# A change to a kernel

A Trainium2 kernel in Tile. Each change is traced through the code before it is run; then its result is given, and at the end why.

## The kernel

This version passes the check below. Parts that the changes do not touch are left out, as marked.

~~~python
from contextlib import ExitStack
import concourse.bass as bass
import concourse.tile as tile
from concourse import mybir
from concourse.masks import make_identity
from concourse._compat import with_exitstack
F32 = mybir.dt.float32
I32 = mybir.dt.int32
U32 = mybir.dt.uint32
AF = mybir.ActivationFunctionType
ALU = mybir.AluOpType
AX = mybir.AxisListType
P = 128
# ... lines 14 to 34 left out
):
    nc = tc.nc
    B, N, D = x.shape
    J = ctx_in.shape[1]
    H = fside.shape[1]
    INNER = wq.shape[1]
    DH = INNER // H
    E, _, FF = wg.shape
    C = D // P
    NP = H // 2
    TOK = B * N
    TB = 512
    NS = TB // P
    NG = TOK // TB
    GPB = N // TB
    NF = FF // P
    FT = FF - NF * P
    HJ = H * J
    JA = 64
    JR = J - JA
    NR = 2
    HR = H // NR
    KC = NP + NR
    W = 16
    N2 = NP // 2
    NA = KC * P
    DE = D + E
    HB = TB // J
    banks = [(h, min(HB, H - h)) for h in range(0, H, HB)]
    assert banks[-1][1] * J + E <= TB
    assert N2 == 4
    assert FT == 64 and DH == 64 and C == 2 and JR <= W and H * W == NR * P and B * W == JA
# ... lines 67 to 70 left out
    FLEX = (E + 1) // 2
    NONE = (HMAX - 4 * NPAIR) // 2 - FLEX
    RARE = 1
    ROWS = E * TOK + (NONE + 1) * P
    G_EARLY = NG - 4
    EARLY = 6
    assert E * (2 * P - 1) + 2 * P * (EARLY - 1) < 2 * G_EARLY * TB
    x_v = x.flatten_outer_dims().rearrange("(g p s) d -> g p s d", p=P, s=NS)
    out_r = out.flatten_outer_dims()
    out_v = out_r.rearrange("(g p s) d -> g p s d", p=P, s=NS)
    ctx.enter_context(tc.manual_schedule())
# ... lines 82 to 87 stand in the diff
    eps_t = const.tile([P, 1], F32, name="eps_t")
    nc.vector.memset(eps_t, EPS)
    ones = const.tile([P, P], F32, name="ones")
    nc.vector.memset(ones, 1.0)
    seen = const.tile([P, E], F32, name="seen")
    nc.vector.memset(seen, 0.0)
    tab = ctx.enter_context(tc.tile_pool(name="tab", bufs=1))
    ps_mm = ctx.enter_context(tc.tile_pool(name="ps_mm", bufs=5, space=bass.MemoryType.PSUM))
    ps_sc = ctx.enter_context(tc.tile_pool(name="ps_sc", bufs=1, space=bass.MemoryType.PSUM))
    assert len(banks) == 3
    stat = ctx.enter_context(tc.tile_pool(name="stat", bufs=4))
    halves = [ExitStack() for _ in range(2)]
    ctx.enter_context(halves[1])
    attention = ctx.enter_context(ExitStack())
    BH = B // 2
    def mm_tile(name):
        return ps_mm.tile([P, TB], F32, tag="mm", name=name)
    turn_of = [0]
    def bank_tile(name):
        turn_of[0] = (turn_of[0] + 1) % 8
        if turn_of[0] < 5:
            return mm_tile(name)
        k = turn_of[0] - 5
        return ps_sc.tile([P, TB], F32, tag=f"sc{k}", name=name)
    def evict(k, dst, src):
        if k % 2:
            nc.vector.tensor_copy(dst, src)
        else:
            nc.scalar.copy(dst, src)
    g_half, u_half = {}, {}
    for i in (1, 0):
        apool = halves[i].enter_context(tc.tile_pool(name=f"apool{i}", bufs=1))
        g_half[i] = apool.tile([P, BH, C, HJ + E], F32, name=f"g{i}")
        u_half[i] = apool.tile([P, BH, KC, DE], F32, name=f"u{i}")
    g_sb = [g_half[b // BH][:, b % BH] for b in range(B)]
    u_sb = [u_half[b // BH][:, b % BH] for b in range(B)]
# ... lines 124 to 126 left out
    def warm(ks):
        for k in ks:
            nc.tensor.matmul(
                bank_tile(f"warm{k}")[:, :D], idle[:, :P], idle, start=True, stop=True
# ... lines 131 to 137 left out
    def moments(src, n, name):
        k = src.shape[1]
        st = stat.tile([P, k, 6], F32, tag="bn", name=f"bn_{name}")
        mv = stat.tile([P, k, 2], F32, tag="mv", name=f"mv_{name}")
        for i in range(k):
            nc.vector.bn_stats(st[:n, i, :], src[:n, i, :])
        for i in range(k):
            nc.vector.bn_aggr(mv[:n, i, :], st[:n, i, :])
        return mv
    pools = {}
    zs, an_of = [], []
    def open_attention():
        for name, bufs in (("xpool", 3), ("qpool", 2), ("rpool", 2)):
# ... lines 151 to 157 stand in the diff
            nc.gpsimd.memset(an[:, H * JA :], 0.0)
    xg = {}
    def load_x(g):
        xg[g] = pools["xpool"].tile([P, NS, D], F32, tag="x", name=f"x{g}")
        nc.sync.dma_start(out=xg[g], in_=x_v[g])
    zscale, zstats = {}, {}
    def query_stats(g, s):
        if g not in zstats:
            zstats[g] = stat.tile([P, NS, 6], F32, tag="bnq", name=f"bn_q{g}", bufs=2)
        return nc.vector.bn_stats(zstats[g][:, s, :], xg[g][:, s, :])
    def query_variance(g):
        st = zstats.pop(g)
        mv = stat.tile([P, NS, 2], F32, tag="mvq", name=f"mv_q{g}", bufs=2)
        for s in range(NS):
            nc.vector.bn_aggr(mv[:, s, :], st[:, s, :])
        var = stat.tile([P, NS], F32, tag="qvar", name=f"qvar{g}")
        nc.vector.tensor_scalar(var, mv[:, :, 1], 1.0 + EPS, EPS * EPS, ALU.mult, ALU.add)
        zscale[g] = [mv, var]
    def query_root(g):
        sd = stat.tile([P, NS], F32, tag="qsd", name=f"qsd{g}")
        nc.scalar.activation(sd, zscale[g][1], AF.Sqrt)
        zscale[g].append(sd)
    def query_scale(g):
        mv, _, sd = zscale[g]
# ... lines 182 to 188 stand in the diff
        nc.vector.tensor_scalar(
            zs[i % 2][:, : D - 1], xg[g][:, s, : D - 1], mv[:, s, 0:1], r[:, s : s + 1],
            ALU.subtract, ALU.mult,
        )
    def query_turn(i):
        z = zs[i % 2]
        pz = mm_tile(f"pz{i}")
        for c in range(C):
            nc.tensor.transpose(pz[:, c * P : (c + 1) * P], z[:, c * P : (c + 1) * P], ident)
        zT = zTs[i] = pools["qpool"].tile([P, C, P], F32, tag="zT", name=f"zT{i}")
        nc.scalar.copy(zT.rearrange("p c t -> p (c t)"), pz[:, : C * P])
    def scores(i, k):
        zT = zTs[i]
        h, n = banks[k]
        if k == 0:
            nmx[i] = stat.tile([P, H], F32, tag="mx", name=f"mx{i}")
        psc = pscs[k] = ps_sc.tile([P, TB], F32, tag=f"sc{k}", name=f"psc{i}_{k}")
        w = n * J + (E if h + n == H else 0)
        for c in range(C):
            nc.tensor.matmul(
                psc[:, :w], zT[:, c, :], g_sb[i // NS // GPB][:, c, h * J : h * J + w],
                start=(c == 0), stop=(c == C - 1),
            )
        nc.vector.tensor_reduce(
            nmx[i][:, h : h + n], psc[:, : n * J].rearrange("p (h j) -> p h j", h=n), AX.X,
            ALU.max, negate=True,
        )
    def exponentials(i, k):
# ... lines 217 to 226 stand in the diff
        if s == 0:
            lgs[g] = pools["rpool"].tile([P, NS, E], F32, tag="lg", name=f"lg{g}")
        n = banks[-1][1] * J
        nc.scalar.activation(
            lgs[g][:, s, :], pscs[len(banks) - 1][:, n : n + E], AF.Copy,
# ... lines 232 to 243 stand in the diff
        )
        nc.vector.tensor_tensor(
# ... lines 246 to 275 stand in the diff
        po = pos.pop(i)
        nc.vector.tensor_tensor(xg[g][:, s, :], po[:, :D], xg[g][:, s, :], ALU.add)
        nc.vector.tensor_tensor(lgs[g][:, s, :], po[:, D:DE], lgs[g][:, s, :], ALU.add)
    def residual_stats(i):
        g, s = divmod(i, NS)
        if s == 0:
            fstats[g] = stat.tile([P, NS, 6], F32, tag="bnf", name=f"bn_f{g}", bufs=2)
        nc.vector.bn_stats(fstats[g][:, s, :], xg[g][:, s, :])
    vsides = ExitStack()
    vside = vsides.enter_context(tc.tile_pool(name="vside", bufs=1))
    with ExitStack() as kvs:
        kside = kvs.enter_context(tc.tile_pool(name="kside", bufs=1))
# ... lines 288 to 300 left out
        wo_sb = vside.tile([P, NP, DE], F32, name="wo_sb")
# ... lines 302 to 304 left out
        for i in range(2):
            at = slice(i * BH, (i + 1) * BH)
            nc.sync.dma_start(out=cx[:J, at], in_=ctx_in[at].rearrange("b j d -> j b d"))
# ... lines 308 to 318 left out
        fill = kside.tile([P, ROWS * 2 // P], I32, name="fill")
        nc.gpsimd.memset(fill, NOWHERE)
        nc.gpsimd.dma_start(out=list_d.rearrange("(p n) t -> p (n t)", p=P), in_=fill)
# ... lines 322 to 330 left out
        nc.scalar.activation(csd[:J], cmv[:J, :, 1], AF.Sqrt, bias=eps_t[:J])
# ... lines 332 to 334 left out
        pc = bank_tile("pc")
        for c in range(C):
            nc.tensor.transpose(
                pc[:, 2 * c : 2 * c + 2], crows[:, c * P : (c + 1) * P], ident[:2, :2]
# ... lines 339 to 369 left out
        for b in range(B):
# ... lines 371 to 375 left out
            else:
                nc.scalar.activation(
                    cn[:J, b, :], cx[:J, b, :], AF.Identity,
                    bias=cm[:J, b : b + 1], scale=cr[:J, b : b + 1],
# ... lines 380 to 384 left out
        for c in range(C):
# ... lines 386 to 395 left out
            else:
                nc.scalar.activation(
                    cT[:, c, :], pt[:, : B * J], AF.Identity,
                    bias=cwb[:, c, 1:2], scale=cwb[:, c, 0:1],
# ... lines 400 to 498 left out
        before = const.tile([P, P], F32, name="before")
# ... lines 500 to 532 left out
        for n in range(NP):
# ... lines 534 to 539 left out
            for c in range(C):
                for t in range(2):
# ... lines 542 to 549 left out
                    at = slice(h * J, (h + 1) * J)
# ... lines 551 to 579 left out
        def turn_wo(k, c):
            pt = bank_tile(f"pwo{k}_{c}")
            for q in range(TB // P):
                nc.tensor.transpose(
                    pt[:, q * P : (q + 1) * P], wo_sb[:, k + q, c * P : (c + 1) * P], ident
                )
            evict(c, woT[:, c, k * P : k * P + TB], pt)
        def wo_logits():
            pl = bank_tile("pwl")
            for c in range(C):
                for i in range(2):
                    nc.tensor.matmul(
                        pl[i * WC : (i + 1) * WC, :], wc_all[:, c, :],
                        woT[:, c, i * TB : (i + 1) * TB], start=(c == 0), stop=(c == C - 1),
                    )
            nc.scalar.copy(wl, pl[: 2 * WC, :])
        def turn_logits():
            pt = bank_tile("pwlt")
            for q in range(QB):
                nc.tensor.transpose(
                    pt[:, q * 2 * WC : (q + 1) * 2 * WC], wl[:, q * P : (q + 1) * P],
                    ident[: 2 * WC, : 2 * WC],
                )
            nc.vector.tensor_copy(
                wo_sb[:, :, D:].rearrange("p (i q) e -> p i q e", i=2),
                pt[:, : QB * 2 * WC].rearrange("p (q i e) -> p i q e", q=QB, i=2)[:, :, :, :E],
            )
        def context_values(k):
            n = k // 2 + k % 2 * N2
            pv = bank_tile(f"pv{n}")
            for c in range(C):
                nc.tensor.matmul(
                    pv[:, : B * J], wv_sb[:, c, n * P : (n + 1) * P], cT[:, c, :],
                    start=(c == 0), stop=(c == C - 1),
                )
            src = pv[:, : B * J].rearrange("p (b j) -> p b j", b=B)
            evict(k, vals[:, n], src[:, :, 0:JA])
            evict(k, vrem[:, n, :, :JR], src[:, :, JA:J])
        def quarters_of(n, name, left, new):
            pus = [new(f"{name}_{t}") for t in range(2)]
            for k in range(2):
                for t, pu in enumerate(pus):
                    half = slice(64 * t, 64 * t + 64)
                    nc.tensor.matmul(
                        pu[64 * k : 64 * k + 64, :DE], left(n + k * N2)[half],
# ... lines 625 to 627 left out
        def first_keys(b, n, new):
            pus = quarters_of(n, f"pu{b}_{n}", lambda m: vals[:, m, b, :], new)
            for t, pu in enumerate(pus):
                evict(t, u_sb[b][:, 2 * n + t, :], pu[:, :DE])
        def other_keys(n):
            pus = quarters_of(
                n, f"pur{n}", lambda m: vrem[:, m].rearrange("p b w -> p (b w)"), bank_tile
            )
            for t, pu in enumerate(pus):
                evict(t, urem[:, 2 * n + t, :], pu[:, :DE])
        def other_keys_placed(b):
            for k in range(2):
                for q in range(2 * N2 // NR):
                    at = (2 * q + k) * W
                    nc.sync.dma_start(
                        out=u_sb[b][at : at + JR, NP:, :],
                        in_=urem[64 * k + b * W : 64 * k + b * W + JR].rearrange(
# ... lines 645 to 693 stand in the diff
            tc.add_manual_dep(
                i.ins, other.ins.name,
                mybir.DependencyInfo(mybir.DependencyClass.Sync, mybir.DependencyReason.DATA),
                reason=reason,
            )
    PRODUCT = "product"
    wide = [P, NS, E]
    routed = {}
    def small(g, name, shape=(P, NS), dt=F32):
        return pools["rpool"].tile(list(shape), dt, tag=f"r_{name}", name=f"r_{name}{g}")
    def over(t):
        return t.unsqueeze(2).to_broadcast(wide)
    def residual(g):
        nc.sync.dma_start(out=out_v[g], in_=xg[g])
        mv = stat.tile([P, NS, 2], F32, tag="mvf", name=f"mv_f{g}", bufs=2)
        st = fstats.pop(g)
# ... lines 710 to 712 left out
    def root(g):
        sd = routed[g]["sd"] = small(g, "sd")
        nc.scalar.activation(sd, routed[g]["mv"][:, :, 1], AF.Sqrt, bias=eps_t)
    def logits(g):
# ... lines 717 to 719 left out
        lg = lgs.pop(g)
# ... lines 721 to 723 left out
        yield v.tensor_reduce(mx, lg, AX.X, ALU.max)
# ... lines 725 to 727 left out
    def normalised(g):
        y = pools["rpool"].tile([P, NS, D], F32, tag="y", name=f"y{g}", bufs=1)
# ... lines 730 to 736 left out
    def choices(g):
        v = nc.vector
        pb = routed[g]["pb"]
        sm, rs = small(g, "sm"), small(g, "rs")
        yield v.tensor_reduce(sm, pb, AX.X, ALU.add)
        yield v.reciprocal(rs, sm)
        yield v.tensor_tensor(pb, pb, over(rs), ALU.mult)
        m, o = [small(g, "m0"), small(g, "m1")], [small(g, "o0", wide), small(g, "o1", wide)]
        rest, top = small(g, "rest", wide), small(g, "top")
        for k, left in enumerate((pb, rest)):
            if k:
                yield v.scalar_tensor_tensor(rest, o[0], -2.0, pb, ALU.mult, ALU.add)
            yield v.tensor_reduce(m[k], left, AX.X, ALU.max)
            yield v.tensor_tensor(o[k], left, over(m[k]), ALU.is_equal)
            yield v.tensor_tensor(o[k], o[k], rank, ALU.mult)
            yield v.tensor_reduce(top, o[k], AX.X, ALU.max)
            yield v.tensor_tensor(o[k], o[k], over(top), ALU.is_equal)
        both, rb = small(g, "both"), small(g, "rb")
        yield v.tensor_tensor(both, m[0], m[1], ALU.add)
        yield v.reciprocal(rb, both)
        sel = small(g, "sel", wide)
        yield v.tensor_tensor(sel, o[0], o[1], ALU.add)
# ... lines 759 to 772 left out
    def ranks(g):
        pp = routed[g]["pp"] = mm_tile(f"pp{g}")
        sel, cums = routed[g]["sel"], routed[g]["cums"]
        nc.tensor.matmul(
            pp[:, : NS * E], before, sel.rearrange("p s e -> p (s e)"), start=True, stop=False
        )
        nc.tensor.matmul(
            pp[:, : NS * E], ones, cums.rearrange("p s e -> p (s e)"), start=False, stop=True
        )
    def places(g):
        v = nc.vector
        o, pp, entries = (routed[g][k] for k in ("o", "pp", "entries"))
        at = small(g, "at", wide)
        yield v.tensor_tensor(
            at, pp[:, : NS * E].rearrange("p (s e) -> p s e", s=NS), base, ALU.add
        )
        for k in range(2):
            yield v.tensor_tensor(o[k], o[k], at, ALU.mult)
            place, place_i = small(g, f"pl{k}"), small(g, f"pli{k}", (P, NS), I32)
            yield v.tensor_reduce(place, o[k], AX.X, ALU.add)
            yield v.tensor_copy(place_i, place)
            for s in range(NS):
                i = nc.gpsimd.indirect_dma_start(
                    out=list_d[:, :],
                    out_offset=bass.IndirectOffsetOnAxis(ap=place_i[:, s : s + 1], axis=0),
                    in_=entries[k].bitcast(I32)[:, s, :], in_offset=None,
                    bounds_check=E * TOK - 1, oob_is_err=False,
                )
                for other in sent:
                    tc.declare_no_dep(i.ins, other.ins, reason="other places of the lists")
                sent.append(i)
# ... lines 804 to 811 left out
    tabs = {}
    def place(name, src, n, step, size, shift=None, halves=False):
# ... lines 814 to 841 left out
        at = tab.tile([P, n], F32, name=f"{name}_at")
# ... lines 843 to 852 left out
        if halves:
            two = at.rearrange("p (m h) -> p m h", h=2)
            n //= 2
            at = tab.tile([P, n], F32, name=f"{name}_both")
# ... lines 857 to 860 left out
        tabs[name] = (ei, ai)
# ... lines 862 to 868 left out
    def early_blocks():
        v = nc.vector
        yield from count_of("early")
        full = row("full")
        ends = steps.rearrange(by_pair, t=4)[:, :, 1:, 0]
        begun = tab.tile(list(ends.shape), F32, name="early_begun")
        yield v.tensor_tensor(
            begun, ends, tabs["early_count"].unsqueeze(2).to_broadcast(list(ends.shape)), ALU.is_le
        )
        yield v.tensor_reduce(full, begun, AX.X, ALU.add)
        yield from place("early", full, EARLY, P, TOK // 2)
        yield from within("early", full, EARLY, taken)
    def late_blocks():
        v = nc.vector
        yield from count_of("late")
        rows = {n: row(n) for n in ("pairs", "used", "units", "alone", "halves")}
        pairs, used, units, alone, half = rows.values()
        begun = steps
        yield v.tensor_tensor(
            begun, steps, tabs["late_count"].unsqueeze(2).to_broadcast([P, E, NU]), ALU.is_lt
        )
        yield v.tensor_reduce(pairs, begun.rearrange(by_pair, t=4)[:, :, :, 3], AX.X, ALU.add)
        yield v.tensor_tensor(pairs, pairs, taken, ALU.subtract)
        yield from place("pair", pairs, NPAIR - EARLY, P, TOK // 2, taken)
        yield from within("pair", pairs, NPAIR - EARLY, used)
        yield v.tensor_tensor(used, used, taken, ALU.add)
        yield v.tensor_scalar(used, used, 2.0, None, ALU.mult)
        yield v.tensor_reduce(units, begun.rearrange(by_unit, t=2)[:, :, :, 1], AX.X, ALU.add)
        yield v.tensor_tensor(units, units, used, ALU.subtract)
        yield from place("one", units, NONE, P, TOK, used)
        yield from within("one", units, NONE, alone)
        yield v.tensor_tensor(used, used, alone, ALU.add)
        yield v.tensor_scalar(used, used, 2.0, None, ALU.mult)
        yield v.tensor_reduce(half, begun, AX.X, ALU.add)
        yield v.tensor_tensor(half, half, used, ALU.subtract)
        yield from place("flex", half, 2 * FLEX, U, TOK, used, halves=True)
        total = tab.tile([P, 1], I32, name="flex_total")
        yield v.tensor_copy(total, tabs["flex_ends"][:, E - 1 : E])
        tabs["flex_total"] = total
    LEAD = 2
    NB_W, NB_Y = LEAD + 2, LEAD + 1
    TS = 2 * P
# ... lines 911 to 913 left out
    blocks = [(2, i, "early") for i in range(EARLY)]
    made = {"one": 0, "flex": 0}
    for i in range(NPAIR - EARLY):
        blocks.append((2, i, "pair"))
        if i < NPAIR - EARLY - LAST_PAIRS:
            kind = "flex" if i % 3 == 1 and made["flex"] < FLEX - RARE else "one"
            blocks.append((1, made[kind], kind))
            made[kind] += 1
    assert made == {"one": NONE, "flex": FLEX - RARE} and RARE == 1 and LAST_PAIRS > 3
    NBLK = len(blocks)
    blocks.append((1, FLEX - RARE, "flex"))
    lists = {1: list_d[:, :], 2: list_d.rearrange("(r h) t -> r (h t)", h=2)}
    wgus, downs, xTs, cos = {}, {}, {}, {}
    hids, wds, yins, ids = [], [], [], []
    late = {}
    def of(tiles, j):
        return tiles[j % len(tiles)] if j < NBLK else late[id(tiles)]
    def open_late():
        attention.close()
        pool = ctx.enter_context(tc.tile_pool(name="late", bufs=1, side="right"))
        for key, shape, name in (
            ("w2", [P, C, 2 * FF], "w2"), ("d2", [P, NF + 1, D], "d2"),
# ... lines 936 to 939 left out
        ):
            late[key] = pool.tile(shape, F32, name=name)
        for t in (late["d2"], late[id(wds)]):
            nc.gpsimd.memset(t[0:64, NF, :], 0.0)
        for key in (id(yins), "co"):
            nc.gpsimd.memset(late[key], 0.0)
    def open_experts():
        for name, bufs in (("wpool", LEAD + 1), ("fpool", 1), ("spool", 2)):
            pools[name] = ctx.enter_context(tc.tile_pool(name=name, bufs=bufs))
        f = pools["fpool"]
        hids.extend(f.tile([P, NF + 1, TS], F32, name=f"hid{i}") for i in range(2))
        wds.extend(f.tile([P, NF + 1, D], F32, name=f"wd{i}") for i in range(NB_W))
        yins.extend(f.tile([P, 2, D], F32, name=f"yin{i}") for i in range(NB_Y))
        ids.extend(f.tile([P, b[0], 2], I32, name=f"ids{j}") for j, b in enumerate(blocks))
        for t in hids + wds:
# ... lines 955 to 961 stand in the diff
        )
        two = kind == "flex"
# ... lines 964 to 982 stand in the diff
        )
# ... lines 984 to 989 stand in the diff
            out=dst, out_offset=None, in_=src,
            in_offset=bass.IndirectOffsetOnAxis(ap=offsets, axis=0), **kw,
        )
    def tokens(j):
        nh, i, kind = blocks[j]
        got = gather(
            ids[j].rearrange("p h t -> p (h t)"), lists[nh], tabs[kind][1][:, i : i + 1]
        )
        if j in (0, EARLY):
            after(got, sent, "all places of the lists")
    def inputs(j):
        for h in range(blocks[j][0]):
            bound = TOK if j >= EARLY else G_EARLY * TB
            gather(of(yins, j)[:, h, :], y_d[:bound, :], ids[j][:, h, 0:1], bound)
    def turned_tile(j):
        xT = xTs[j] = late["xT"] if j >= NBLK else pools["spool"].tile(
# ... lines 1006 to 1012 stand in the diff
            for q in range(0, P, Q):
                yield nc.vector.transpose(
                    xT[q : q + Q].rearrange("p c (h t) -> p h c t", t=P)[:, :nh, :, a : a + Q],
                    of(yins, j)[a : a + Q].rearrange("p h (c d) -> p h c d", d=P)[
                        :, :nh, :, q : q + Q
                    ],
                )
    def turn(j):
        nh, xT = blocks[j][0], turned_tile(j)
        px = ps_sc.tile([P, TB], F32, tag="sc0", name=f"px{j}").rearrange("p (c t) -> p c t", c=C)
        for c in range(C):
            for h in range(nh):
                nc.tensor.transpose(
                    px[:, c, h * P : (h + 1) * P], of(yins, j)[:, h, c * P : (c + 1) * P], ident
                )
        nc.scalar.copy(xT[:, :, : nh * P], px[:, :, : nh * P])
    UP = [FF + FB + f * P for f in range(FA // P)] + [FF + FT + f * P for f in range(NF - FA // P)]
    def hidden_pair(j, also={}, upcoming=iter(())):
        (w,), xT, hid = wgus.pop(j), xTs.pop(j), hids[j % 2]
        for f in range(NF + 1):
            pg = mm_tile(f"pg{j}_{f}").rearrange("p (g t) -> p g t", g=2)
            for g, at in enumerate((f * P, UP[f]) if f < NF else (f * P,)):
                for c in range(C):
                    nc.tensor.matmul(
                        pg[:, g, :], w[:, c, at : at + P], xT[:, c, :],
                        start=(c == 0), stop=(c == C - 1),
                    )
            sl = pools["spool"].tile([P, TS], F32, tag="sl", name=f"sl{j}_{f}")
            if f < NF:
                nc.scalar.activation(sl, pg[:, 0, :], AF.Silu)
                nc.vector.tensor_tensor(hid[:, f, :], pg[:, 1, :], sl, ALU.mult)
            else:
                nc.scalar.activation(sl[64:128, :], pg[0:64, 0, :], AF.Silu)
                nc.vector.tensor_tensor(
                    hid[64:128, NF, :], pg[64:128, 0, :], sl[64:128, :], ALU.mult
                )
            pump()
            if f > 1:
                advance(upcoming, 4)
            for fn in also.get(f, ()):
                fn()
# ... lines 1054 to 1057 left out
    def hidden_one(j, upcoming=iter(())):
        ws, xT = wgus.pop(j), xTs.pop(j)
        hs = hss[j] = late["hs"] if j >= NBLK else pools["spool"].tile(
            [P, FF], F32, tag="hs", name=f"hs{j}", bufs=1
        )
        pgs = {}
        for k, (at, n) in (("g", (0, FA)), ("u", (FF + FB, FA)), ("b", (FA, 2 * FB))):
            pgs[k] = mm_tile(f"ps{k}{j}")
            for c in range(C):
                for w, rows in zip(ws, lanes(ws)):
                    nc.tensor.matmul(
                        pgs[k][rows, :n], xT[:, c, rows], w[:, c, at : at + n],
# ... lines 1070 to 1072 left out
        advance(upcoming, 8)
# ... lines 1074 to 1081 left out
    def hidden_turn(j):
        hs, hid = hss.pop(j), of(hids, j)
        for k in range(0, NF + 1, 3):
            ph = mm_tile(f"ph{j}_{k}")
            for q in range(3):
                at = min((k + q) * P, FF - P)
                nc.tensor.transpose(ph[:, q * P : (q + 1) * P], hs[:, at : at + P], ident)
# ... lines 1089 to 1091 left out
            else:
                nc.scalar.copy(hid[:, k : k + 3, :P], src)
    def down(j):
        ds, hid, nh = downs.pop(j), of(hids, j), blocks[j][0]
        co = cos[j] = late["co"] if j >= NBLK else pools["spool"].tile(
            [P, 2, D], F32, tag="co", name=f"co{j}", bufs=3
        )
        for h in range(nh):
            po = down_tile(j, h)
            for f in range(NF + 1):
                for d, rows in zip(ds, lanes(ds)):
                    at = slice(h * P + rows.start, h * P + rows.stop)
                    nc.tensor.matmul(
                        po[rows, :D], hid[:, f, at], d[:, f, :], start=(f == 0), stop=(f == NF)
                    )
            nc.vector.tensor_scalar(
                co[:, h, :], po[:, :D], ids[j].bitcast(F32)[:, h, 1:2], None, ALU.mult
            )
    def down_tile(j, h):
        po_next[0] = 3 - po_next[0]
        return ps_sc.tile([P, TB], F32, tag=f"sc{po_next[0]}", name=f"po{j}_{h}")
    def split(j):
        if blocks[j][2] != "flex":
            return
        alone[j] = pools["fpool"].tile([P, 2], I32, name=f"alone{j}")
        for h, off in enumerate((nowhere[1], nowhere[0])):
            nc.vector.tensor_scalar(alone[j][:, h : h + 1], ids[j][:, 0, 0:1], off, None, ALU.add)
# ... lines 1119 to 1124 left out
    def adding(j, rows):
        sent = []
        for h in range(blocks[j][0]):
            i = nc.gpsimd.indirect_dma_start(
                out=out_r, out_offset=bass.IndirectOffsetOnAxis(ap=rows_of(j, h, rows), axis=0),
                in_=cos[j][:, h, :], in_offset=None, bounds_check=TOK - 1, oob_is_err=False,
                compute_op=ALU.add,
# ... lines 1132 to 1134 left out
            sent.append(i)
    STEP, HOLD = 6, 3
    rest, held = [], [0]
    def pump():
# ... lines 1139 to 1141 left out
        for _ in range(STEP if rest else 0):
            got = next(rest[0], None)
            if got is None:
                rest.pop(0)
                if not rest:
                    fetch()
                return
            if got is PRODUCT:
# ... lines 1150 to 1156 stand in the diff
            ("inputs", inputs, LEAD), ("tokens", tokens, LEAD + 2),
        ):
            if name == "inputs":
                while ahead["tokens"] < min(now[0] + LEAD + 1, end):
# ... lines 1161 to 1167 stand in the diff
    def late_ready():
        return "flex_total" in tabs
    def advance(what, n=None):
        for _ in range(n) if n is not None else iter(int, 1):
            if next(what, None) is None:
                return True
        return False
    def routing(g):
        yield from residual(g)
        root(g)
        yield from logits(g)
        exponential(g)
        yield from normalised(g)
        yield from choices(g)
        yield from listed(g)
    def listed(g):
        yield PRODUCT
# ... lines 1185 to 1244 stand in the diff
                advance(residual(q))
                root(q)
            if g + 1 < NG:
                query_root(g + 1)
# ... lines 1249 to 1257 stand in the diff
                advance(normalised(q))
            if g + 2 < NG:
                load_x(g + 2)
        if early is not None:
# ... lines 1262 to 1283 stand in the diff
    for j in range(LAST):
        now[0] = j
        if j == EARLY:
            assert not rest
            open_late()
        fetch()
        if j == EARLY + 1:
            count = nc.values_load(
                tabs["flex_total"][0:1, 0:1], min_val=0, max_val=2 * FLEX
            )
        if j == RARE_AT - 1:
            tokens(NBLK)
            inputs(NBLK)
        if j == RARE_AT:
            weights(NBLK)
# ... lines 1299 to 1305 stand in the diff
            turn(j + 1)
        advance(upcoming)
        if j:
            split(j + 1)
            down(j - 1)
            for r in rounds_of(j - 1):
                adding(*r)
        if blocks[j][0] == 1:
            hidden_turn(j)
        if j == RARE_AT:
            split(NBLK)
            with tc.If(count > 2 * (FLEX - RARE)):
                turn(NBLK)
# ... lines 1319 to 1322 left out
        elif j > RARE_AT and rare:
            adding(*rare.pop(0))
    assert not rare
    hidden_pair(LAST, {1: [lambda: down(LAST - 1), lambda: adding(*rounds_of(LAST - 1)[0])]})
# ... lines 1327 to 1335 left out
def kernel(**inputs):
# ... lines 1337 to 1343 left out
    for name in _INS:
        a = _np.ascontiguousarray(inputs[name])
        arrays[f"in_{name}_dram"] = a
        args.append(nc.dram_tensor(f"in_{name}_dram", a.shape, _mybir.dt.from_np(a.dtype), kind="ExternalInput").ap())
    for i, (shape, dtype) in enumerate(_OUTS):
        dt = _mybir.dt.from_np(_np.dtype(dtype))
        args.append(nc.dram_tensor(f"out_{i}_dram", shape, dt, kind="ExternalOutput").ap())
# ... lines 1351 to 1355 left out
~~~

## The check

Each version is built for the chip and then run in the instruction-level simulator with its race detector on. The run must end, and the outputs must be finite and agree with the reference within bounds. A version can fail by a data race, a semaphore race, a deadlock, NaN or inf, wrong values, a read of memory that it has not written, or a refusal by the build. The simulator fills memory that was never written with NaN and refuses most reads of bytes that still belong to an earlier tile. Tile gives a tile its slot at its first write; tiles of one tag take their slots in the order in which the code first writes them, while other ready work may be reordered; a deadlock over slots is found when the kernel is built.

## Change 1, to the kernel above

~~~diff
--- before.py
+++ after.py
@@ -82,6 +82,7 @@
     const = ctx.enter_context(tc.tile_pool(name="const", bufs=1))
     dram = ctx.enter_context(tc.tile_pool(name="dram", bufs=1, space=bass.MemoryType.DRAM))
     y_d = dram.tile([TOK, D], F32, name="y_d")
+    a_d = [dram.tile([P, NA], F32, name=f"a_d{i}") for i in range(2)]
     list_d = dram.tile([ROWS, 2], I32, name="list_d")
     ident = const.tile([P, P], F32, name="ident")
     make_identity(nc, ident)
@@ -151,7 +152,7 @@
             pools[name] = attention.enter_context(tc.tile_pool(name=name, bufs=bufs, side="right"))
         q = pools["qpool"]
         zs.extend(q.tile([P, D], F32, name=f"z{i}", bufs=1) for i in range(2))
-        an_of.extend(q.tile([P, NA], F32, name=f"an{i}", bufs=1) for i in range(2))
+        an_of.append(q.tile([P, NA], F32, name="an", bufs=1))
         for z in zs:
             nc.gpsimd.memset(z[:, D - 1 : D], 1.0)
         for an in an_of:
@@ -182,7 +183,7 @@
         r = stat.tile([P, NS], F32, tag="qr", name=f"qr{g}")
         nc.vector.reciprocal(r, sd)
         zscale[g] = (mv, r, sd)
-    zTs, exs, ans, lgs, aTs, nmx, fstats, pscs = {}, {}, {}, {}, {}, {}, {}, {}
+    zTs, exs, sms, lgs, aTs, nmx, fstats, pscs = {}, {}, {}, {}, {}, {}, {}, {}
     def query(i):
         g, s = divmod(i, NS)
         mv, r, _ = zscale[g]
@@ -217,10 +218,11 @@
         h, n = banks[k]
         if k == 0:
             exs[i] = pools["qpool"].tile([P, H, J], F32, tag="ex", name=f"ex{i}")
+            sms[i] = stat.tile([P, H], F32, tag="sm", name=f"sm{i}")
         for q in range(n):
             nc.scalar.activation(
                 exs[i][:, h + q, :], pscs[k][:, q * J : (q + 1) * J], AF.Exp,
-                bias=nmx[i][:, h + q : h + q + 1],
+                bias=nmx[i][:, h + q : h + q + 1], accum_out=sms[i][:, h + q : h + q + 1],
             )
     def queries_logits(i):
         g, s = divmod(i, NS)
@@ -232,12 +234,10 @@
             scale=zscale[g][2][:, s : s + 1],
         )
     def attention_weights(i):
-        ex = exs.pop(i)
-        sm = stat.tile([P, H], F32, tag="sm", name=f"sm{i}")
-        nc.vector.tensor_reduce(sm, ex, AX.X, ALU.add)
+        ex, sm = exs.pop(i), sms.pop(i)
         rs = stat.tile([P, H], F32, tag="rs", name=f"rs{i}")
         nc.vector.reciprocal(rs, sm)
-        an = ans[i] = an_of[i % 2]
+        an = an_of[0]
         nc.vector.tensor_tensor(
             an[:, : H * JA].rearrange("p (h j) -> p h j", h=H), ex[:, :, 0:JA],
             rs.unsqueeze(2).to_broadcast([P, H, JA]), ALU.mult,
@@ -246,30 +246,27 @@
             an[:, H * JA :].rearrange("p (h w) -> p h w", w=W)[:, :, :JR], ex[:, :, JA:J],
             rs.unsqueeze(2).to_broadcast([P, H, JR]), ALU.mult,
         )
-    TURNS = [(k, min(4, KC - k)) for k in range(0, KC, 4)]
-    pas = {}
+    Q = 32
+    NQ = P // Q
     def weights_turn(i):
-        for k, m in TURNS:
-            pa = pas[k] = mm_tile(f"pa{i}_{k}")
-            for q in range(m):
-                nc.tensor.transpose(
-                    pa[:, q * P : (q + 1) * P], ans[i][:, (k + q) * P : (k + q + 1) * P], ident
-                )
-    def weights_copy(i, t):
-        if t == 0:
-            aTs[i] = pools["qpool"].tile([P, KC, P], F32, tag="aT", name=f"aT{i}")
-        k, m = TURNS[t]
-        nc.scalar.copy(
-            aTs[i][:, k : k + m, :].rearrange("p k t -> p (k t)"), pas[k][:, : m * P]
-        )
+        turned = pools["qpool"].tile([P, NQ, Q, KC], F32, tag="anT", name=f"anT{i}", bufs=1)
+        nc.vector.transpose(
+            turned.rearrange("p q t k -> p q k t"), an_of[0].rearrange("p (k q t) -> p q k t", q=NQ, t=Q)
+        )
+        aT = aTs[i] = pools["qpool"].tile([P, NQ, Q * KC], F32, tag="aT", name=f"aT{i}")
+        there = a_d[i % 2]
+        nc.sync.dma_start(out=there, in_=turned.rearrange("p q t k -> p (q t k)"))
+        by_key = there.rearrange("(a i) (q m) -> q i a m", i=Q, q=NQ)
+        for q in range(NQ):
+            nc.sync.dma_start(out=aT[q * Q : (q + 1) * Q], in_=by_key[q])
     pos = {}
     def values(i):
         b = i // NS // GPB
-        aT = aTs.pop(i)
+        aT = aTs.pop(i).rearrange("p a (t k) -> p (a t) k", k=KC)
         po = pos[i] = mm_tile(f"po{i}")
         for n in range(KC):
             nc.tensor.matmul(
-                po[:, :DE], aT[:, n, :], u_sb[b][:, n, :], start=(n == 0), stop=(n == KC - 1)
+                po[:, :DE], aT[:, :, n], u_sb[b][:, n, :], start=(n == 0), stop=(n == KC - 1)
             )
     def attended(i):
         g, s = divmod(i, NS)
@@ -645,49 +642,49 @@
                             "p (r q) d -> p r q d", r=NR
                         )[:, :, q, :],
                     )
-        EARLY_V = 5
-        QB = TB // P
-        for n in range(EARLY_V):
-            if n < 2:
-                for c in range(C):
-                    turn_wo(n * QB, c)
-            elif n == 3:
-                wo_logits()
-            context_values(n)
-            if n == 3:
-                for q in range(NS):
-                    query_stats(0, q)
-                query_variance(0)
-                query_root(0)
-                query_scale(0)
-        turn_logits()
         def fill(*what, new=mm_tile):
             for b, n in what:
                 first_keys(b, n, new)
-        context_values(EARLY_V)
-        fill((0, 0), (1, 0), (2, 0), (3, 0), new=bank_tile)
+        def first_scores(k):
+            scores(0, k)
+            exponentials(0, k)
+        QB = TB // P
+        for q in range(NS):
+            query_stats(0, q)
+        query_variance(0)
+        query_root(0)
+        query_scale(0)
         nc.scalar.activation(junk, eps_t, AF.Exp)
-        context_values(EARLY_V + 1)
-        fill((0, 1), (1, 1), new=bank_tile)
-        context_values(EARLY_V + 2)
+        for n in range(2):
+            for c in range(C):
+                turn_wo(n * QB, c)
+            context_values(n)
+        query(0)
+        context_values(2)
+        query(1)
+        wo_logits()
+        query_turn(0)
+        context_values(3)
+        turn_logits()
+        context_values(4)
+        first_scores(0)
+        context_values(5)
+        first_scores(1)
+        fill((0, 0))
+        first_scores(2)
+        query_turn(1)
+        queries_logits(0)
+        fill((0, 1))
+        context_values(6)
+        attention_weights(0)
+        weights_turn(0)
+        context_values(7)
         for n in range(N2):
             other_keys(n)
         for b in range(B):
             other_keys_placed(b)
-        query(0)
-        fill((0, 2), (1, 2))
-        query_turn(0)
-        query(1)
-        fill((0, 3), (1, 3))
-        for k in range(len(banks)):
-            scores(0, k)
-            exponentials(0, k)
-            if k == 0:
-                fill((2, 1), (3, 1))
-                query_turn(1)
-            else:
-                fill((1 + k, 2))
-    left = [(2, 3), (3, 3)]
+        fill((0, 2), (0, 3))
+    left = {(i, k): [(i, k)] if k else [(i, 3), (i, 0)] for i in range(1, B) for k in range(3)}
     sent = []
     def after(i, others, reason):
         for other in others:
@@ -955,7 +952,8 @@
             nc.gpsimd.memset(t[0:64, NF, :], 0.0)
         for t in yins:
             nc.gpsimd.memset(t, 0.0)
-    def weights(j):
+    partly = []
+    def weights(j, in_parts=False):
         _, i, kind = blocks[j]
         w = late["w"] if j >= NBLK else pools["wpool"].tile(
             [P, C, 2 * FF], F32, tag="wgu", name=f"wgu{j}"
@@ -964,19 +962,25 @@
         wgus[j] = (w, late["w2"]) if two else (w,)
         downs[j] = (of(wds, j), late["d2"]) if two else (of(wds, j),)
         at = 2 * i if two else i
-        load(tabs[kind][0][0:1, at : at + 1], w, downs[j][0])
+        parts = load(tabs[kind][0][0:1, at : at + 1], w, downs[j][0])
+        if in_parts:
+            partly.append(parts)
+        else:
+            advance(parts)
     def weights_upper(j):
         _, i, kind = blocks[j]
         if kind == "flex":
-            load(tabs[kind][0][0:1, 2 * i + 1 : 2 * i + 2], late["w2"], late["d2"])
+            advance(load(tabs[kind][0][0:1, 2 * i + 1 : 2 * i + 2], late["w2"], late["d2"]))
     def load(number, w, d):
         e = nc.values_load(number, engines=[mybir.EngineType.SP], min_val=0, max_val=E - 1)
         wg_v = wg.rearrange("e (c p) f -> e p c f", p=P)[bass.ds(e, 1)].rearrange("o p c f -> (o p) c f")
         wu_v = wu.rearrange("e (c p) f -> e p c f", p=P)[bass.ds(e, 1)].rearrange("o p c f -> (o p) c f")
         nc.sync.dma_start(out=w[:, :, 0:FF], in_=wg_v)
+        yield
         nc.sync.dma_start(out=w[:, :, FF : FF + FT], in_=wu_v[:, :, NF * P :])
         nc.sync.dma_start(out=w[:, :, FF + FT : FF + FB], in_=wu_v[:, :, FA : NF * P])
         nc.sync.dma_start(out=w[:, :, FF + FB :], in_=wu_v[:, :, 0:FA])
+        yield
         nc.sync.dma_start(
             out=d[:, 0:NF, :],
             in_=wd[bass.ds(e, 1), 0 : NF * P, :].rearrange("o (f p) d -> p (o f) d", p=P),
@@ -984,6 +988,7 @@
         nc.sync.dma_start(
             out=d[64:128, NF, :], in_=wd[bass.ds(e, 1), NF * P : FF, :].rearrange("o p d -> (o p) d")
         )
+        yield
     def gather(dst, src, offsets, bound=None):
         kw = {} if bound is None else dict(bounds_check=bound - 1, oob_is_err=False)
         return nc.gpsimd.indirect_dma_start(
@@ -1006,7 +1011,6 @@
             [P, C, TS], F32, tag="xT", name=f"xT{j}"
         )
         return xT
-    Q = 32
     def turning(j):
         nh, xT = blocks[j][0], turned_tile(j)
         for a in range(0, P, Q):
@@ -1150,7 +1154,7 @@
                 held[0] = HOLD
                 return
     ahead = {"weights": 0, "inputs": 0, "tokens": 0, "weights_upper": 0}
-    def fetch():
+    def fetch(in_parts=False):
         end = NBLK if late_ready() else EARLY
         for name, fn, lead in (
             ("weights", weights, LEAD), ("weights_upper", weights_upper, LEAD + 1),
@@ -1161,7 +1165,7 @@
                     tokens(ahead["tokens"])
                     ahead["tokens"] += 1
             while ahead[name] < min(now[0] + lead + 1, end):
-                fn(ahead[name])
+                fn(ahead[name], in_parts) if name == "weights" else fn(ahead[name])
                 ahead[name] += 1
     now = [0]
     po_next = [2]
@@ -1185,60 +1189,55 @@
         ranks(g)
         yield from places(g)
     N_SUB = NG * NS
+    LAG = 2
     chosen, early = None, None
     for i in range(N_SUB + 1):
         g, s = divmod(i, NS)
         now_on = i < N_SUB
-        q = g - 1
+        d = i - LAG
+        gr, sr = divmod(i - 1, NS)
+        q = gr - 1
         if now_on:
+            if s == 3 and g + 1 < NG:
+                query_scale(g + 1)
             if i:
                 scores(i, 0)
-                if i < 3:
-                    fill(left[i - 1])
+                fill(*left.get((i, 0), ()))
                 exponentials(i, 0)
-            if i > 1:
-                residual_stats(i - 2)
+            if d > 0:
+                residual_stats(d - 1)
             if i:
                 scores(i, 1)
+                fill(*left.get((i, 1), ()))
             if 0 < i < N_SUB - 1:
                 query(i + 1)
             if i:
+                exponentials(i, 1)
                 scores(i, 2)
-        if i:
-            weights_turn(i - 1)
-            weights_copy(i - 1, 0)
-            weights_copy(i - 1, 1)
-        if i == 2:
-            vsides.close()
-        if now_on and i:
-            exponentials(i, 1)
-        if 0 < i < N_SUB - 1:
-            query_turn(i + 1)
-        if now_on and i:
-            exponentials(i, 2)
-        if i:
-            weights_copy(i - 1, 2)
-        if now_on:
-            queries_logits(i)
-            if s == 1 and q > 0:
-                ranks(q - 1)
-            if i == (G_EARLY + 1) * NS + 2:
-                early = early_blocks()
-                advance(early, 2)
+                fill(*left.get((i, 2), ()))
+            if i == B - 1:
+                vsides.close()
+            if 0 < i < N_SUB - 1:
+                query_turn(i + 1)
+            if i:
+                exponentials(i, 2)
+                queries_logits(i)
         else:
+            residual_stats(d - 1)
             turn(0)
+        if i and sr == 1 and q > 0:
+            ranks(q - 1)
+        if i - 1 == (G_EARLY + 1) * NS + 2:
+            early = early_blocks()
+            advance(early, 2)
+        if d >= 0:
+            values(d)
+        if now_on and s == 0 and g + 1 < NG:
+            for k in range(NS):
+                query_stats(g + 1, k)
+        if i and sr == 0 and q > 0:
             advance(chosen)
-            ranks(q - 1)
-            residual_stats(i - 2)
-        if i:
-            values(i - 1)
-        if now_on and s == 0:
-            if g + 1 < NG:
-                for k in range(NS):
-                    query_stats(g + 1, k)
-            if q > 0:
-                advance(chosen)
-        if now_on and s == 1:
+        if i and sr == 1:
             if g + 1 < NG:
                 query_variance(g + 1)
             if q >= 0:
@@ -1249,9 +1248,7 @@
             nc.scalar.activation(junk, eps_t, AF.Exp)
             if q > 0:
                 advance(places(q - 1))
-        if now_on and s == 2:
-            if g + 1 < NG:
-                query_scale(g + 1)
+        if i and sr == 2:
             if q >= 0:
                 advance(logits(q))
                 exponential(q)
@@ -1262,22 +1259,34 @@
             if advance(early, 7):
                 early = None
                 now[0] = -1
-                fetch()
-        if now_on and s == 3 and q >= 0:
+                fetch(in_parts=True)
+        elif partly and advance(partly[0], 1):
+            partly.pop(0)
+        if i and sr == 3 and q >= 0:
             chosen = choices(q)
             advance(chosen, 14)
-        if now_on:
+        if now_on and i:
             attention_weights(i)
-        if i:
-            attended(i - 1)
-        if i == BH * GPB * NS:
+            weights_turn(i)
+        if d >= 0:
+            attended(d)
+        if i == BH * GPB * NS + 1:
             halves[0].close()
             open_experts()
-    turn(1)
-    advance(places(NG - 2))
-    residual_stats(N_SUB - 1)
-    rest.append(routing(NG - 1))
-    rest.append(late_blocks())
+    advance(chosen)
+    residual_stats(N_SUB - 2)
+    for parts in partly:
+        advance(parts)
+    def last_values():
+        values(N_SUB - 1)
+        attended(N_SUB - 1)
+        residual_stats(N_SUB - 1)
+        rest.append(routing(NG - 1))
+        rest.append(late_blocks())
+    in_first = {
+        0: [lambda: ranks(NG - 2)], 1: [lambda: advance(places(NG - 2)), last_values],
+        3: [lambda: turn(1)],
+    }
     LAST = NBLK - 1
     RARE_AT = NBLK - LAST_PAIRS
     assert all(blocks[j][2] != "flex" for j in range(RARE_AT - 2, NBLK))
@@ -1299,7 +1308,7 @@
             weights_upper(NBLK)
         upcoming = turning(j + 1) if j >= EARLY else iter(())
         if blocks[j][0] == 2:
-            hidden_pair(j, upcoming=upcoming)
+            hidden_pair(j, {} if j else in_first, upcoming)
         else:
             hidden_one(j, upcoming)
         if 0 < j < EARLY:
~~~

### Trace

1. The diff, in order.
 - `a_d`: two DRAM tiles [P, NA].
 - `an_of`: one `an` tile instead of two.
 - `sms` replaces `ans`. `exponentials` gains `accum_out` into tag `sm`, and the DVE sum goes.
 - `weights_turn`: PE transposes and `weights_copy` are replaced by one DVE transpose into tag `anT` (bufs=1), a store to `a_d[i % 2]`, and four loads into tag `aT`. `values` reads `aT[:, :, n]`.
 - Prologue reordered: scores of 0, the `fill` calls, `context_values`. `left` becomes a dict.
 - `weights` gains `in_parts`, and `partly` is added. `load` becomes a generator with three bare `yield`s, driven by `advance`.
 - `Q` moves up. `fetch` gains `in_parts`.
 - Main loop: `LAG = 2`, routing by `gr, sr`, close points at `i == B - 1` and `BH*GPB*NS + 1`.
 - Tail: `last_values` and `in_first`.

2. Shapes. N2 = 4 gives NP = 8, H = 16, KC = 10, NA = 1280, and B = 4 from B*W = 64. Does the turned layout keep meaning? The Trainium skill's VectorE page says a DVE transpose turns 32×32 blocks independently. So `turned[32a+t, q, i, k] = an[32a+i, k*128+q*32+t]`. The store puts it at `a_d[32a+t, q*320+i*10+k]`. `by_key[q]` is indexed [t, a, m], so `aT[q*32+t, a, i*10+k]` is `an[32a+i, k*128+(q*32+t)]`. The `aT[:, :, n]` view is then 128 keys by 128 tokens with step 10, the old operand. The values agree.

3. Orders around `an`, `anT`, `a_d` and `aT`. Trip i=1 writes `an`, turns it, and stores to `a_d[1]`. Trip i=2 issues `values(0)` first, then `weights_turn(2)` takes the `aT` slot of 0. The last reader of that slot comes earlier in the code, so no slot cycle forms. All of these are pool tiles, DRAM included, so the store-to-load wait and the reuse waits are generated. At the end, i=N_SUB runs `values(N_SUB-2)` and `last_values` runs N_SUB-1. Nothing is skipped.

4. `sms[i]` is created at k==0. All 16 columns are written over the three banks, 6+6+4 for a J near 77, before `attention_weights(i)` pops it. Trip 0 has its sums from `first_scores(0..2)`. The ScalarE accumulator output is legal per the ScalarE page.

5. Prologue. `context_values(k)` produces n = 0,4,1,5,2,6,3,7. `fill((0, 0))` needs 0 and 4, and `fill((0, 1))` needs 1 and 5; both follow calls 0..5. (0,2),(0,3) and `other_keys` come after call 7. `turn_logits` precedes the first fill. The `sc2` tile of `first_scores(2)` is last read by `queries_logits(0)`, before the next `bank_tile`. This closes.

6. `left` at i=1 holds (1,3),(1,0),(1,1),(1,2), and likewise for 2 and 3. `vsides.close()` at i=3 comes after `fill(*left.get((3, 2), ()))`. `u_sb[1]` is first used at d = GPB*NS ≥ 4, which is trip 6 or later. `halves[0].close()` at BH*GPB*NS+1 follows `values(BH*GPB*NS-1)` of the same trip. This closes too.

7. `early` now starts at i = N_SUB-9. Trips up to N_SUB-1 give 2+9*7 = 65 advances before `turn(0)`. The yield count of `count_of`, `place` and `within` is left out, so this stays open and carries no verdict.

8. Weight loads: who writes `w[:, :, FF:]` and `d`? `load` now runs `nc.sync.dma_start(out=w[:, :, 0:FF], in_=wg_v)` and then `yield` with no value. The consumer is:
 `if next(what, None) is None:` / `return True`.
 A bare `yield` makes `next` return None, the same object as the exhaustion default. Does any caller tell them apart? Other generators yield instructions or `PRODUCT`, so they never meet this. `load` yields None at its first stop.

9. Followed by hand for `weights(0, in_parts=True)`. `fetch(in_parts=True)` with now=-1 appends the generators of j=0 and j=1 to `partly`; no DMA has run. On a later trip `elif partly and advance(partly[0], 1)` calls `next` once. It reads the expert number, issues the `[:, :, 0:FF]` DMA and yields None, so `advance` returns True and `partly.pop(0)` discards the generator. The remaining DMAs, three for `w` and two for `d`, are never issued. The tail's `for parts in partly: advance(parts)` would also stop after one piece.

10. For the other path, `advance(load(...))` in `weights_upper` and `advance(parts)` in `weights` run with n=None. The first `next` gives None and the loop returns. So every block, j=0 to the last, receives only the gate columns 0..FF of its weights.

11. The first reader is `hidden_pair(0)`. At f=0 with g=0, `at` is 0 and the columns are in the written part. With g=1, `at = UP[0] = FF + FB`, so `w[:, c, FF+FB : FF+FB+128]` feeds a matmul. No printed line other than `load` writes that range of `wgu0`. `wgu` tiles come from `wpool`, opened by `open_experts` right after `halves[0].close()`, so the bytes are either fresh or still those of a closed attention tile. No memset in printed lines covers `wgu`. `down(0)` would meet the same in `d[:, 0:NF, :]`.

12. Remaining places. Tile gives `wgu0` its slot at its first write, the gate DMA, so the build has a written tile and no slot cycle arises from the missing parts. `in_first` only adds calls inside `hidden_pair(0)`, and f=0 issues the offending matmul before any of them except `ranks`. The `residual_stats(d - 1)` calls cover up to N_SUB-3 in the loop, then N_SUB-2 and N_SUB-1 after it.

13. Weighing. The transpose path, reorder and lag hold on the printed lines. The generator fault is certain on every schedule: `advance` drops `load` at its first bare `yield`, so the up weights and down weights are never fetched. The forecast is that the run stops at the first matmul of block 0 reading `w` at FF+FB, a read of memory never written under that tile or still holding another tile's data. Wrong hidden values would be the next form if the read were let through.

Verdict before the run: it reads memory that it has not written, or goes out of bounds (chance of passing: 4 in 100).

### Result

The version read memory that it had not written, or went out of bounds.

~~~text
RuntimeError: Attempt to read data for sbuf tensor wgu0_3214 (id: 515) accessed memory that's potentially conflicting with
  - g0_97 (line 121, id: 12)
~~~

## Trying a fix

Steps 8 to 11 found this fault: `wgu0_3214` is the first block's `w`, unwritten past `FF`, and `g0_97` is the `halves[0]` tile whose old bytes lie there. `load` must yield values other than None; changing `advance` instead would touch every other generator's counts.

~~~diff
--- before.py
+++ after.py
@@ -977,9 +977,9 @@
         wu_v = wu.rearrange("e (c p) f -> e p c f", p=P)[bass.ds(e, 1)].rearrange("o p c f -> (o p) c f")
         nc.sync.dma_start(out=w[:, :, 0:FF], in_=wg_v)
-        yield
+        yield True
         nc.sync.dma_start(out=w[:, :, FF : FF + FT], in_=wu_v[:, :, NF * P :])
         nc.sync.dma_start(out=w[:, :, FF + FT : FF + FB], in_=wu_v[:, :, FA : NF * P])
         nc.sync.dma_start(out=w[:, :, FF + FB :], in_=wu_v[:, :, 0:FA])
-        yield
+        yield True
         nc.sync.dma_start(
             out=d[:, 0:NF, :],
@@ -989,5 +989,5 @@
             out=d[64:128, NF, :], in_=wd[bass.ds(e, 1), NF * P : FF, :].rearrange("o p d -> (o p) d")
         )
-        yield
+        yield True
     def gather(dst, src, offsets, bound=None):
         kw = {} if bound is None else dict(bounds_check=bound - 1, oob_is_err=False)
~~~

`advance` now runs `load` to its end, and a generator leaves `partly` only after all six DMAs; the tail finishes any remainder before `hidden_pair(0)`. No tile or space total changes. The expert number in `e` must now stay valid across trips, and the down weights are written for the first time. A fault in the later blocks could still have been hidden, but the printed orders there hold, so a pass is likely. Chance of passing: 84 in 100.

The patched version passed the check.

The pass confirms the cause: the patch cures the fault in the simulator (not run on a chip) and gives up no part of the change. None of the three changed `yield` lines ran alone, and the third adds only a step, since no DMA follows it. "Must yield values other than None" and "every other generator's counts" are false: a default object other than None in `advance` would also do, and counts change only where a generator yields None. No other printed generator shows the slip.

## Why change 1 failed

The rule is in the code's own helper: `if next(what, None) is None: return True` cannot tell a yielded None from the end. In the passing kernel `load` was a plain function that ran all its loads in one call, so it never met that test.

A chip would be harmed: by the code the up and down weights never arrive, so its matmuls would use stale bytes (not run).

The trace in hindsight. The trace's forecast was right, and steps 8 to 11 decided it.

Step 12 is false in "before any of them except `ranks`": the `also` functions run after the matmuls of their f, so `ranks` at key 0 also comes later. The finding is unaffected.

Step 4's "J near 77" is a guess, since J is not printed and 7+7+2 banks would also fit the printed asserts. Step 8's claim on other generators and step 11's on memsets rest partly on left-out lines.

Step 7's doubt on the yield count is settled for the simulator by the patched version's pass.

To carry over. When a plain function is turned into a generator driven by a helper that treats None as the end, check what each `yield` hands back, and whether everything after the first stop is still issued, and each write before its tile is read.
